# A change to a kernel

A Trainium2 kernel in raw Bass. Each change is traced through the code before it is run; then its result is given, and at the end why.

## The inputs

From the reference program:

~~~python
kernel_name = 'mk_dlrm_tower_d1_rec_r8_636a32'
~~~

The reference program's inputs, by name, type and shape:

~~~text
dense_ctx: float32 [512, 16]
ids: int32 [512, 27]
tbl_0: float32 [1250, 128]
tbl_1: float32 [12500, 128]
tbl_2: float32 [125000, 128]
tbl_3: float32 [1000, 128]
tbl_4: float32 [1000, 128]
tbl_5: float32 [1250, 128]
tbl_6: float32 [1250, 128]
tbl_7: float32 [1000, 128]
tbl_8: float32 [1000, 128]
tbl_9: float32 [1250, 128]
tbl_10: float32 [1250, 128]
tbl_11: float32 [12500, 128]
tbl_12: float32 [1000, 128]
tbl_13: float32 [1000, 128]
tbl_14: float32 [12500, 128]
tbl_15: float32 [12500, 128]
tbl_16: float32 [1000, 128]
tbl_17: float32 [1250, 128]
tbl_18: float32 [1250, 128]
tbl_19: float32 [1000, 128]
tbl_20: float32 [1000, 128]
tbl_21: float32 [1250, 128]
tbl_22: float32 [12500, 128]
tbl_23: float32 [1250, 128]
tbl_24: float32 [12500, 128]
tbl_25: float32 [1250, 128]
tbl_26: float32 [1000, 128]
W_top1: float32 [367, 512]
b_top1: float32 [512]
W_top2: float32 [512, 256]
b_top2: float32 [256]
W_top3: float32 [256, 1]
~~~

## The kernel

This version passes the check below. Lines that stand in the diff are not repeated here, as marked.

~~~python
from contextlib import ExitStack
import concourse.bass as bass
from concourse import mybir
F32 = mybir.dt.float32
F32R = mybir.dt.float32r
I32 = mybir.dt.int32
U32 = mybir.dt.uint32
ALU = mybir.AluOpType
ACT = mybir.ActivationFunctionType
P = 128
QUAD = 32
QUADS = P // QUAD
BANK = 512
TGROUP = 4
EXACT_ROWS = 4096
# ... lines 16 to 29 stand in the diff
def pair_place(lower, upper, features):
    low = low_columns(features)
    if upper > low:
        return (upper - low - 1) % QUADS, lower, (upper - low - 1) // QUADS
    return (upper - 1) // (TILES - 1), moved_row(features) + lower, (upper - 1) % (TILES - 1)
def moved_row(features):
    return features - 1 - QUADS
def slot_order(features):
    return list(PICKED) + [t for t in range(features) if t not in PICKED]
def dlrm_tower(nc, ids, ids_picked, dense, picked, gathered, w1, b1, w2, b2, w3, out):
    K = len(picked)
    F = K + len(gathered)
    CHUNKS = ids.shape[1]
    DROWS, B = dense.shape[1:]
    D = gathered[0].shape[1]
    H1 = w1.shape[2]
    H2 = w2.shape[2]
# ... lines 47 to 53 stand in the diff
    HOT = [sum(PER_ROW[:p]) for p in range(NSETS + 1)]
    MOST = max(PER_ROW)
    SET_OF = [p for p in range(NSETS) for _ in range(WIDTH[p])]
    BLOCKS = P // QUADS
# ... lines 58 to 64 stand in the diff
    PER_QUADRANT = TILES - 1
    MOVES = -(-LOW // PER_QUADRANT)
    assert 0 < LOW <= QUADS * PER_QUADRANT and MOVED + LOW <= QUAD and CHUNKS == ROWBUFS + 1 == 4
    assert w1.shape[1] == TILES
    LATE = F - QUADS
    EARLY_GROUPS = -(-(LATE - K) // TGROUP)
    GROUP_STARTS = [K + -(-(LATE - K) * q // EARLY_GROUPS) for q in range(EARLY_GROUPS + 1)] + [F]
    GROUPS = list(zip(GROUP_STARTS[:-1], GROUP_STARTS[1:]))
    NG = len(GROUPS)
# ... lines 74 to 81 stand in the diff
        def ps(name, shape):
            return ctx.enter_context(nc.psum_tensor(name, shape, F32))
        def sem(name):
# ... lines 85 to 90 stand in the diff
        w3_sb = sb("w3_sb", [P, OB2])
# ... lines 92 to 109 stand in the diff
        acc = ps("acc", [P, 4, BANK])
        wide = ps("wide", [P, 2, BANK])
        tp = ps("tp", [P, 2, TGROUP, P])
        s_ids = sem("s_ids")
        s_idsp = sem("s_idsp")
        s_w1 = sem("s_w1")
        s_w2 = sem("s_w2")
        s_small = sem("s_small")
        s_dense = sem("s_dense")
        s_y = sem("s_y")
        s_rownum = sem("s_rownum")
        s_table = [sem(f"s_table{i}") for i in range(TABLEBUFS)]
        s_gath = [[sem(f"s_gath{c}_{q}") for q in range(NG)] for c in range(CHUNKS)]
        s_zeroident = sem("s_zeroident")
        s_ident = sem("s_ident")
        s_cleared = sem("s_cleared")
        s_idsf = sem("s_idsf")
        s_chooser = sem("s_chooser")
        s_spread = sem("s_spread")
        s_wanted = sem("s_wanted")
        s_onehot = sem("s_onehot")
# ... lines 131 to 144 stand in the diff
        s_h1 = sem("s_h1")
        s_h1out = [sem(f"s_h1out{i}") for i in range(2)]
        s_h2 = sem("s_h2")
        s_h2out = [sem(f"s_h2out{i}") for i in range(2)]
        s_yacc = sem("s_yacc")
        s_yout = sem("s_yout")
        def h1_order(c):
            return (0, 1, 2, 3) if c % 2 == 0 else (2, 3, 0, 1)
        def h1_bank(o):
            return acc[:, o, 0:P]
        def h2_bank(c, o):
            return h1_bank(h1_order(c)[o])
        def y_bank(c):
            return h2_bank(c, 0)[0:1]
        def h1_done(c, o):
            return c * OB1 + h1_order(c).index(o) + 1
        def h1_left(c, o):
# ... lines 162 to 169 stand in the diff
            return c * P + s * BLOCKS + g
        def of_sample(c, s, g, a, b):
            return embT[:, sample(c, s, g):sample(c, s, g) + 1, a:b].rearrange("d o t -> d (o t)")
        def emb_out(copy, n):
            c, (a, b) = n // NG, GROUPS[n % NG]
            return copy(embT[:, c * P:(c + 1) * P, a:b], tp[:, n % 2, 0:b - a, :].rearrange("d t b -> d b t"))
        def end_out(copy, bank):
            a = LATE + HALF * bank
            return copy(embT[:, LASTC * P:(LASTC + 1) * P, a:a + HALF],
                        tp[:, bank, 0:HALF, :].rearrange("d t b -> d b t"))
        def columns_out(copy, c, h, s, rows_of, tiles):
            b0 = s * BLOCKS + h * REGION
            for j in range(QUADS):
                last = copy(pairs[QUAD * j:QUAD * j + rows_of.shape[0], c, tiles, b0:b0 + REGION],
# ... lines 184 to 205 stand in the diff
            def load_table(i):
                if i >= TABLEBUFS:
                    sp.wait_ge(s_low, i - TABLEBUFS + 1)
                k = PER_ROW[SET_OF[i]]
                rows_of = picked[i].rearrange("(p k) d -> p k d", k=k)
                cut = PR // 16 * 16
                for a, b in ((0, cut), (cut, PR)):
                    sp.dma_start(table[a:b, i % TABLEBUFS, 0:k, :], rows_of[a:b]).then_inc(s_table[i % TABLEBUFS], 16)
            sp.dma_start(idx[:, :, :], ids).then_inc(s_ids, 16)
            sp.dma_start(ids_int[:, :], ids_picked).then_inc(s_idsp, 16)
            for i in range(K):
                load_table(i)
            sp.dma_start(w3_sb[:, :], w3).then_inc(s_small, 16)
            sp.dma_start(b1_sb[:, :], b1).then_inc(s_small, 16)
            sp.dma_start(b2_sb[:, :], b2).then_inc(s_small, 16)
            sp.wait_ge(s_cleared, 1)
            for j in range(QUADS):
# ... lines 223 to 229 stand in the diff
                for j in range(MOVES):
                    u0, u1 = PER_QUADRANT * j, min(PER_QUADRANT * (j + 1), LOW)
                    at = QUAD * j + MOVED
                    sp.dma_start(pairs[at:at + u1, c, 0:u1 - u0, :],
                                 stage[0:u1, c % 2, u0:u1, :]).then_inc(s_moved[c % 2], 16)
            def store_y(c):
                sp.wait_ge(s_yout, c + 1)
# ... lines 237 to 252 stand in the diff
                                    base=0, pattern=[[-1, P]], channel_multiplier=1).then_inc(s_ident, 1)
            pool.wait_ge(s_ids, 16)
            for c in range(CHUNKS):
                if c == ROWBUFS:
                    pool.wait_ge(s_tp, NG)
                for q, (a, b) in enumerate(GROUPS):
                    for t in range(a - K, b - K):
                        pool.indirect_dma_start(
                            rows[:, c % ROWBUFS, t, :], None, gathered[t],
                            bass.IndirectOffsetOnAxis(ap=idx[:, c, t:t + 1].bitcast(U32), axis=0),
                        ).then_inc(s_gath[c][q], 16)
        @block.tensor
        def _(pe):
            def spread(p):
# ... lines 267 to 273 stand in the diff
                def times(part, t, k, start, stop):
                    return nc.tensor.matmul(acc[:, pick_bank(p, t), :], part[:, p % 2, t, k, :],
                                            onehot[:, (HOT[p] + k) % HOTBUFS, t, :], start=start, stop=stop)
                if p >= 2:
                    pe.wait_ge(s_pickout, p - 1)
                first = HIGHS_FIRST if p == 0 else 1
                for t in range(WIDTH[p]):
                    pe.wait_ge(s_high, FIRST[p] + t + 1)
                    for k in range(first):
                        if t == 0:
                            pe.wait_ge(s_onehot, HOT[p] + k + 1)
                        times(high, t, k, k == 0, False)
                for t in range(WIDTH[p]):
                    pe.wait_ge(s_low, FIRST[p] + t + 1)
                    for k in range(first):
                        last = times(low, t, k, False, False)
                        if t == WIDTH[p] - 1:
                            last.then_inc(s_used, 1)
                for k in range(first, PER_ROW[p]):
                    pe.wait_ge(s_onehot, HOT[p] + k + 1)
                    for t in range(WIDTH[p]):
# ... lines 295 to 319 stand in the diff
                if n >= 2:
                    pe.wait_ge(s_emb[n % 2], n // 2)
                for t in range(a, b):
                    last = nc.tensor.transpose(tp[:, n % 2, t - a, :], rows[:, c % ROWBUFS, t - K, :], ident[:, :])
                last.then_inc(s_tp, 1)
            def last_transposes():
                pe.wait_ge(s_gath[LASTC][NG - 1], 16 * (F - LATE))
                for t in range(LATE, F):
                    bank = (t - LATE) // HALF
                    if t == LATE + HALF * bank:
                        pe.wait_ge(s_emb[bank], (END + 1 - bank) // 2)
                    last = nc.tensor.transpose(tp[:, bank, (t - LATE) % HALF, :], rows[:, LASTC % ROWBUFS, t - K, :],
                                               ident[:, :])
                    if t == LATE + HALF * bank + HALF - 1:
# ... lines 334 to 347 stand in the diff
                for g in range(part * (REGION // 2), (part + 1) * (REGION // 2)):
                    for s in range(QUADS):
                        last = nc.tensor.matmul(products(h, columns)[QUAD * s:QUAD * s + columns, g, :],
                                                of_sample(c, s, h * REGION + g, 0, columns),
                                                of_sample(c, s, h * REGION + g, 1, columns + 1), start=True, stop=True)
                if part == 1:
                    last.then_inc(s_gram, 1)
            def late_gram(h, part):
                for e in range(2):
                    pe.wait_ge(s_embend[e], 1)
                    pe.wait_ge(s_pairs[e], REGIONS * LASTC + h + 1)
                for g in range(part * (REGION // 2), (part + 1) * (REGION // 2)):
                    for s in range(QUADS):
                        last = nc.tensor.matmul(products(h, F - LATE)[QUAD * s:QUAD * s + F - 1, g, :],
                                                of_sample(LASTC, s, h * REGION + g, 0, F - 1),
                                                of_sample(LASTC, s, h * REGION + g, LATE, F), start=True, stop=True)
                if part == 1:
                    last.then_inc(s_lategram, 1)
            def layer1_tiles(c, o, tiles):
                for r in tiles:
                    last = nc.tensor.matmul(h1_bank(o), w1_sb[:, r, o * P:(o + 1) * P], pairs[:, c, r, :],
                                            start=(r == 0), stop=(r == TILES - 1))
                if r == TILES - 1:
# ... lines 371 to 377 stand in the diff
                    pe.wait_ge(s_yout, c)
                elif o == before[1]:
                    pe.wait_ge(s_h2out[1], c)
                else:
                    pe.wait_ge(s_h1out[o % 2], h1_left(c - 1, o))
            def layer1(c, blocks):
                pe.wait_ge(s_moved[c % 2], moved_count(c))
# ... lines 385 to 390 stand in the diff
                    i = order[n]
                    pe.wait_ge(s_h1out[i % 2], h1_left(c, i))
                    for o in range(OB2):
                        if n == 0 and o == 1:
                            pe.wait_ge(s_h1out[order[1] % 2], h1_left(c, order[1]))
                        last = nc.tensor.matmul(h2_bank(c, o), w2_sb[:, i, o * P:(o + 1) * P],
                                                h1[:, c % 2, i, :], start=(n == 0), stop=(n == OB1 - 1))
                        if n == OB1 - 1:
                            last.then_inc(s_h2, 1)
            def layer3(c):
                for i in range(OB2):
                    pe.wait_ge(s_h2out[i], c + 1)
                    last = nc.tensor.matmul(y_bank(c), w3_sb[:, i:i + 1], h2[:, c % 2, i, :],
                                            start=(i == 0), stop=(i == OB2 - 1))
                last.then_inc(s_yacc, 1)
# ... lines 406 to 474 stand in the diff
            for e in range(2):
                pe.wait_ge(s_late[e], REGIONS)
            for o in h1_order(LASTC):
                layer1_tiles(LASTC, o, range(TILES - 1, TILES))
            layer2(LASTC)
            layer3(LASTC)
        @block.vector
        def _(dve):
            def one_hot(p, k):
                n = HOT[p] + k
# ... lines 485 to 491 stand in the diff
                k = PER_ROW[p]
                dve.wait_ge(s_high, i + 1)
                if p >= 2:
                    dve.wait_ge(s_used, HOT[p - 1])
                nc.vector.tensor_tensor(low[:, p % 2, t, 0:k, :], table[:, i % TABLEBUFS, 0:k, :],
                                        high[:, p % 2, t, 0:k, :].bitcast(F32), ALU.subtract).then_inc(s_low, 1)
            def transposed(n):
                dve.wait_ge(s_tp, n + 1)
                emb_out(nc.vector.tensor_copy, n).then_inc(s_emb[n % 2], 1)
            def gram_out(c, h):
# ... lines 502 to 508 stand in the diff
                        dve.wait_ge(s_h1, h1_done(c, o))
                        nc.vector.tensor_scalar(h1[:, c % 2, o, :], h1_bank(o), b1_sb[:, o:o + 1], 0.0,
                                                ALU.add, ALU.max).then_inc(s_h1out[0], 1)
            def h2_block(c):
                dve.wait_ge(s_h2, c * OB2 + 1)
                nc.vector.tensor_scalar(h2[:, c % 2, 0, :], h2_bank(c, 0), b2_sb[:, 0:1], 0.0,
                                        ALU.add, ALU.max).then_inc(s_h2out[0], 1)
            def y_row(c):
                dve.wait_ge(s_yacc, c + 1)
# ... lines 518 to 528 stand in the diff
                for k in range(hots_first):
                    one_hot(p, k)
                for t in range(WIDTH[p]):
                    split_low(FIRST[p] + t)
                for k in range(hots_first, PER_ROW[p]):
                    one_hot(p, k)
            dve.wait_ge(s_cleared, 1)
            dve.wait_ge(s_small, 48)
            gram_out(0, 0)
# ... lines 538 to 562 stand in the diff
            h1_blocks(LASTC, h1_order(LASTC))
            h2_block(LASTC)
            y_row(LASTC)
        @block.scalar
        def _(act):
            def split_high(i):
                p, t = SET_OF[i], i - FIRST[SET_OF[i]]
                k = PER_ROW[p]
                act.wait_ge(s_table[i % TABLEBUFS], 32 * (i // TABLEBUFS + 1))
                if p >= 2:
                    act.wait_ge(s_used, HOT[p - 1])
                nc.scalar.copy(high[:, p % 2, t, 0:k, :], table[:, i % TABLEBUFS, 0:k, :]).then_inc(s_high, 1)
            def wanted_out(p):
                act.wait_ge(s_spread, p + 1)
                if p >= 2:
                    act.wait_ge(s_onehot, HOT[p - 1])
                nc.scalar.copy(wanted[:, p % 2, 0:WIDTH[p], :], wide[0:PR, 0:WIDTH[p], :]).then_inc(s_wanted, 1)
            def picked_out(p):
                act.wait_ge(s_used, HOT[p + 1])
                bank = pick_bank(p, 0)
# ... lines 583 to 596 stand in the diff
            def gram_out(c, h):
# ... lines 598 to 604 stand in the diff
                        act.wait_ge(s_h1, h1_done(c, o))
                        nc.scalar.activation(h1[:, c % 2, o, :], h1_bank(o), ACT.Relu,
                                             bias=b1_sb[:, o:o + 1]).then_inc(s_h1out[1], 1)
            def h2_block(c):
                act.wait_ge(s_h2, c * OB2 + 2)
                nc.scalar.activation(h2[:, c % 2, 1, :], h2_bank(c, 1), ACT.Relu,
                                     bias=b2_sb[:, 1:2]).then_inc(s_h2out[1], 1)
            wanted_out(0)
            for t in range(WIDTH[0]):
                split_high(t)
            wanted_out(1)
# ... lines 616 to 652 stand in the diff
                act.wait_ge(s_lategram, h + 1)
                late_out(nc.scalar.copy, LASTC, h, (2, 3)).then_inc(s_late[1], 1)
            h1_blocks(LASTC, h1_order(LASTC))
            h2_block(LASTC)
def kernel(**inputs):
    import numpy as np
    import concourse.bacc as bacc
    from concourse.bass_utils import run_bass_kernel_spmd
    ids, dense, w1 = inputs["ids"], inputs["dense_ctx"], inputs["W_top1"]
    B, F = ids.shape
    h1 = w1.shape[1]
    drows = dense.shape[1] // QUADS
    order = slot_order(F)
    slot_of = {t: n for n, t in enumerate(order)}
    placed = np.zeros((QUADS, QUAD, TILES, h1), w1.dtype)
    pair = 0
    for t in range(F):
        for u in range(t + 1, F):
            lower, upper = sorted((slot_of[t], slot_of[u]))
            placed[pair_place(lower, upper, F)] = w1[pair]
            pair += 1
    placed[:, QUAD - drows:, TILES - 1] = w1[pair:].reshape(QUADS, drows, h1)
    K = len(PICKED)
    laid = {
        "ids": ids[:, order[K:]].reshape(B // P, P, F - K).transpose(1, 0, 2),
        "ids_picked": ids[:, order[:K]].T,
        "dense": dense.T.reshape(QUADS, drows, B),
        "w1": placed.reshape(P, TILES, h1),
        "b1": inputs["b_top1"].reshape(-1, P).T,
        "w2": inputs["W_top2"].reshape(h1 // P, P, -1).transpose(1, 0, 2),
        "b2": inputs["b_top2"].reshape(-1, P).T,
        "w3": inputs["W_top3"].reshape(-1, P).T,
    }
    for t in range(F):
        laid[f"tbl_{t}"] = inputs[f"tbl_{t}"]
    nc = bacc.Bacc("TRN2", target_bir_lowering=False, num_devices=1)
    arrays, ap = {}, {}
    for name, a in laid.items():
        a = np.ascontiguousarray(a)
        arrays[f"in_{name}_dram"] = a
        ap[name] = nc.dram_tensor(f"in_{name}_dram", a.shape, mybir.dt.from_np(a.dtype), kind="ExternalInput").ap()
    out = nc.dram_tensor("out_y_dram", (B // P, 1, P), F32, kind="ExternalOutput").ap()
    tables = [ap[f"tbl_{t}"] for t in order]
    dlrm_tower(nc, ap["ids"], ap["ids_picked"], ap["dense"], tables[:K], tables[K:],
               ap["w1"], ap["b1"], ap["w2"], ap["b2"], ap["w3"], out)
    r = run_bass_kernel_spmd(nc, [arrays], core_ids=[0])
    return r.results[0]["out_y_dram"].reshape(B, 1)
~~~

## The check

Each version is built for the chip and then run in the instruction-level simulator with its race detector on. The run must end, and the outputs must be finite and agree with the reference within bounds. A version can fail by a data race, a semaphore race, a deadlock, NaN or inf, wrong values, a read of memory that it has not written, or a refusal by the build. The simulator fills memory that was never written with NaN and refuses most reads of bytes that still belong to an earlier tile.

## Change 1, to the kernel above

~~~diff
--- before.py
+++ after.py
@@ -16,14 +16,14 @@
 ROWBUFS = 3
 WARMUP = 6
 WARM_AGAIN = 4
-TABLEBUFS = 4
-HOTBUFS = 10
+TABLEBUFS = 3
+HOTBUFS = 16
 HIGHS_FIRST = 4
 HOTS_FIRST = 2
 TILES = 4
 PAIR = 2
-SPLIT_LAST = True
-SETS = ((3, 4), (7, 8), (12, 13), (16, 19), (20, 26), (0,))
+HALVED = 2
+SETS = ((3, 4), (7, 8), (12, 13), (16, 19), (20, 26))
 PICKED = tuple(t for tables in SETS for t in tables)
 def low_columns(features):
     return features - 1 - QUADS * TILES
@@ -47,7 +47,7 @@
     OB1, OB2 = H1 // P, H2 // P
     PR = 125
     NSETS = len(SETS)
-    LASTSET = NSETS - 1
+    WHOLE = NSETS - HALVED
     WIDTH = [len(tables) for tables in SETS]
     FIRST = [sum(WIDTH[:p]) for p in range(NSETS)]
     PER_ROW = [picked[FIRST[p]].shape[0] // PR for p in range(NSETS)]
@@ -58,7 +58,7 @@
     REGION = 16
     REGIONS = BLOCKS // REGION
     assert D == P and B == CHUNKS * P == BANK and F <= QUAD - DROWS and OB1 == 4 and OB2 == 2
-    assert max(WIDTH) <= PAIR and PER_ROW[LASTSET] <= HOTBUFS
+    assert min(PER_ROW) == MOST and max(WIDTH) <= PAIR and HOT[NSETS] - HOT[WHOLE] <= HOTBUFS and HALVED == 2
     assert all(picked[i].shape[0] == PR * PER_ROW[SET_OF[i]] <= EXACT_ROWS for i in range(K))
     LOW = low_columns(F)
     MOVED = moved_row(F)
@@ -74,8 +74,8 @@
     END = CHUNKS * NG - 1
     LASTC = CHUNKS - 1
     HALF = (F - LATE) // 2
-    WHILE_PICKING = (1, 3, 5, 6, 8)
-    assert NG == 4 and LOW <= K and max(b - a for a, b in GROUPS) <= TGROUP and NSETS == 6
+    WHILE_PICKING = (1, 3, 5, 6, 7)
+    assert NG == 5 and LOW <= K and max(b - a for a, b in GROUPS) <= TGROUP and NSETS == 5
     with ExitStack() as ctx:
         def sb(name, shape, dt=F32, within=ctx):
             return within.enter_context(nc.sbuf_tensor(name, shape, dt))
@@ -85,6 +85,8 @@
             return ctx.enter_context(nc.semaphore(name))
         idx = sb("idx", [P, CHUNKS, F - K], I32)
         rows = sb("rows", [P, ROWBUFS, F - K, D])
+        with ExitStack() as loading:
+            ids_int = sb("ids_int", [K, B], I32, within=loading)
         embT = sb("embT", [P, B, F])
         pairs = sb("pairs", [P, CHUNKS, TILES, P])
         ident = sb("ident", [P, P])
@@ -92,18 +94,17 @@
         b1_sb = sb("b1_sb", [P, OB1])
         b2_sb = sb("b2_sb", [P, OB2])
         with ExitStack() as picking:
-            rownum = [sb(f"rownum{p}", [PR, PER_ROW[p]], within=picking) for p in (0, LASTSET)]
-            ids_int = sb("ids_int", [K, B], I32, within=picking)
+            table = sb("table", [PR, TABLEBUFS, MOST, D], within=picking)
             ids_f = sb("ids_f", [K, B], F32R, within=picking)
-            chooser = sb("chooser", [K, K, P], F32R, within=picking)
+            chooser = sb("chooser", [K, K], F32R, within=picking)
+            rownum = sb("rownum", [PR, MOST], within=picking)
             wanted = sb("wanted", [PR, 2, PAIR, B], within=picking)
-            table = sb("table", [PR, TABLEBUFS, MOST, D], within=picking)
             high = sb("high", [PR, 2, PAIR, MOST, D], F32R, within=picking)
             low = sb("low", [PR, 2, PAIR, MOST, D], F32R, within=picking)
             onehot = sb("onehot", [PR, HOTBUFS, PAIR, B], F32R, within=picking)
-        stage = sb("stage", [LOW, 2, LOW, P])
         w1_sb = sb("w1_sb", [P, TILES, H1])
         w2_sb = sb("w2_sb", [P, OB1, H2])
+        stage = sb("stage", [LOW, 2, LOW, P])
         h1 = sb("h1", [P, 2, OB1, P])
         h2 = sb("h2", [P, 2, OB2, P])
         y_sb = sb("y_sb", [1, B])
@@ -131,14 +132,15 @@
         s_high = sem("s_high")
         s_low = sem("s_low")
         s_used = sem("s_used")
-        s_lasthalf = sem("s_lasthalf")
+        s_half = sem("s_half")
         s_pickout = sem("s_pickout")
-        s_lastout = sem("s_lastout")
+        s_halfout = sem("s_halfout")
         s_tp = sem("s_tp")
         s_emb = [sem(f"s_emb{i}") for i in range(2)]
         s_embend = [sem(f"s_embend_{e}") for e in ("dve", "act")]
         s_gram = sem("s_gram")
         s_pairs = [sem(f"s_pairs_{e}") for e in ("dve", "act")]
+        s_stage = [sem(f"s_stage_{e}") for e in ("dve", "act")]
         s_lategram = sem("s_lategram")
         s_late = [sem(f"s_late_{e}") for e in ("dve", "act")]
         s_moved = [sem(f"s_moved{i}") for i in range(2)]
@@ -162,8 +164,10 @@
             return 2 * c + h1_order(c).index(o) // 2 + 1
         def moved_count(c):
             return 16 * MOVES * (c // 2 + 1)
-        def pick_bank(p, t, half=0):
-            return PAIR * ((p + half) % 2) + t
+        def pick_bank(p, t):
+            return PAIR * (p % 2) + t
+        def half_done(p, half):
+            return HALVED * half + p - WHOLE + 1
         def products(h, columns):
             return wide[:, h, 0:REGION * columns].rearrange("p (g n) -> p g n", g=REGION)
         def sample(c, s, g):
@@ -184,22 +188,25 @@
                             rows_of[:, :, j:j + QUADS * (tiles.stop - tiles.start - 1) + 1:QUADS]
                             .rearrange("p g r -> p r g"))
             return last
-        def pairs_out(copy, c, h, strips, tiles):
-            columns = LOW + QUADS * tiles
+        def stage_out(copy, c, h, s, columns):
+            b0 = s * BLOCKS + h * REGION
+            return copy(stage[:, c % 2, :, b0:b0 + REGION],
+                        products(h, columns)[QUAD * s:QUAD * s + LOW, :, 0:LOW].rearrange("p g r -> p r g"))
+        def pairs_out(copy, c, h, strips):
             for s in strips:
-                rows_of = products(h, columns)[QUAD * s:QUAD * s + columns]
-                columns_out(copy, c, h, s, rows_of[:, :, LOW:columns], slice(0, tiles))
-                b0 = s * BLOCKS + h * REGION
-                last = copy(stage[:, c % 2, :, b0:b0 + REGION],
-                            rows_of[0:LOW, :, 0:LOW].rearrange("p g r -> p r g"))
+                columns_out(copy, c, h, s, products(h, F - 1)[QUAD * s:QUAD * s + F - 1, :, LOW:F - 1], slice(0, TILES))
+                last = stage_out(copy, c, h, s, F - 1)
+            return last
+        def early_out(copy, h, strips):
+            for s in strips:
+                last = columns_out(copy, LASTC, h, s, products(h, LATE - 1)[QUAD * s:QUAD * s + LATE - 1, :, LOW:LATE - 1],
+                                   slice(0, TILES - 1))
             return last
         def late_out(copy, c, h, strips):
             for s in strips:
                 rows_of = products(h, F - LATE)[QUAD * s:QUAD * s + F - 1]
                 last = columns_out(copy, c, h, s, rows_of, slice(TILES - 1, TILES))
             return last
-        def tiles_at_once(c):
-            return TILES - 1 if SPLIT_LAST and c == LASTC else TILES
         block = ctx.enter_context(nc.Block())
         @block.sync
         def _(sp):
@@ -223,7 +230,7 @@
                 top = QUAD * (j + 1)
                 sp.dma_start(pairs[top - DROWS:top, :, TILES - 1, :],
                              dense[j].rearrange("d (c b) -> d c b", c=CHUNKS)).then_inc(s_dense, 16)
-            sp.wait_ge(s_lasthalf, 2)
+            sp.wait_ge(s_low, K)
             sp.dma_start(w1_sb[:, :, :], w1).then_inc(s_w1, 16)
             sp.dma_start(w2_sb[:, :, :], w2).then_inc(s_w2, 16)
             def move(c):
@@ -237,16 +244,18 @@
                 sp.dma_start(out[c], y_sb[0:1, c * P:(c + 1) * P]).then_inc(s_y, 16)
             for c in range(CHUNKS):
                 for e in range(2):
-                    sp.wait_ge(s_pairs[e], REGIONS * (c + 1))
+                    if c < LASTC:
+                        sp.wait_ge(s_pairs[e], REGIONS * (c + 1))
+                    else:
+                        sp.wait_ge(s_stage[e], 1)
                 move(c)
             for c in range(CHUNKS):
                 store_y(c)
             sp.wait_ge(s_y, 16 * CHUNKS)
         @block.gpsimd
         def _(pool):
-            for n, p in enumerate((0, LASTSET)):
-                nc.gpsimd.iota(rownum[n][:, :], base=0, pattern=[[1, PER_ROW[p]]], channel_multiplier=PER_ROW[p],
-                               allow_small_or_imprecise_dtypes=True).then_inc(s_rownum, 1)
+            nc.gpsimd.iota(rownum[:, :], base=0, pattern=[[1, MOST]], channel_multiplier=MOST,
+                           allow_small_or_imprecise_dtypes=True).then_inc(s_rownum, 1)
             nc.gpsimd.memset(ident[:, :], 0.0).then_inc(s_zeroident, 1)
             pool.wait_ge(s_zeroident, 1)
             nc.gpsimd.affine_select(out=ident[:, :], in_=ident[:, :], compare_op=ALU.not_equal, fill=1.0,
@@ -267,7 +276,7 @@
                 if p >= 1:
                     pe.wait_ge(s_wanted, p)
                 for t in range(WIDTH[p]):
-                    last = nc.tensor.matmul(wide[:, t, :], chooser[:, FIRST[p] + t, :], ids_f[:, :],
+                    last = nc.tensor.matmul(wide[:, t, :], chooser[:, FIRST[p] + t:FIRST[p] + t + 1].to_broadcast([K, P]), ids_f[:, :],
                                             start=True, stop=True)
                 last.then_inc(s_spread, 1)
             def pick(p):
@@ -295,25 +304,26 @@
                         times(high, t, k, False, False)
                         last = times(low, t, k, False, k == PER_ROW[p] - 1)
                     last.then_inc(s_used, 1)
-            def pick_last(half, k0, k1):
-                p = LASTSET
+            def pick_half(p, half, k0, k1):
                 cols = slice(half * (B // 2), (half + 1) * (B // 2))
-                if k0 == 0:
-                    pe.wait_ge(s_pickout, p - 1 + half)
+                if k0 == 0 and half == 0:
+                    pe.wait_ge(s_pickout, p - 1)
                     for t in range(WIDTH[p]):
                         pe.wait_ge(s_high, FIRST[p] + t + 1)
                         pe.wait_ge(s_low, FIRST[p] + t + 1)
+                if k0 == 0 and half == 1:
+                    pe.wait_ge(s_halfout, half_done(p, 0))
                 for k in range(k0, k1):
                     if half == 0:
                         pe.wait_ge(s_onehot, HOT[p] + k + 1)
                     for t in range(WIDTH[p]):
                         for part in (high, low):
-                            last = nc.tensor.matmul(acc[:, pick_bank(p, t, half), cols], part[:, p % 2, t, k, :],
+                            last = nc.tensor.matmul(acc[:, pick_bank(p, t), cols], part[:, p % 2, t, k, :],
                                                     onehot[:, (HOT[p] + k) % HOTBUFS, t, cols],
                                                     start=(k == 0 and part is high),
                                                     stop=(k == PER_ROW[p] - 1 and part is low))
                 if k1 == PER_ROW[p]:
-                    last.then_inc(s_lasthalf, 1)
+                    last.then_inc(s_half, 1)
             def transposes(n):
                 c, (a, b) = n // NG, GROUPS[n % NG]
                 pe.wait_ge(s_gath[c][n % NG], 16 * (b - a))
@@ -334,14 +344,12 @@
                         last.then_inc(s_tp, 1)
             def gram(c, h, part):
                 n = c * REGIONS + h
-                columns = LOW + QUADS * tiles_at_once(c)
-                last_group = NG * c + NG - 1
-                if tiles_at_once(c) < TILES:
-                    last_group -= 1
+                columns = F - 1 if c < LASTC else LATE - 1
+                groups = NG * (c + 1) if c < LASTC else END
                 if part == 0:
-                    pe.wait_ge(s_lastout, c // 2 + 1)
+                    pe.wait_ge(s_halfout, HALVED * (c // 2 + 1))
                     for bank in range(2):
-                        pe.wait_ge(s_emb[bank], (last_group + 2 - bank) // 2)
+                        pe.wait_ge(s_emb[bank], (groups + 1 - bank) // 2)
                     if n >= 2:
                         for e in range(2):
                             pe.wait_ge(s_pairs[e], n - 1)
@@ -371,7 +379,7 @@
                     last.then_inc(s_h1, 1)
             def bank_free(c, o):
                 if c == 0:
-                    pe.wait_ge(s_lastout, 2)
+                    pe.wait_ge(s_halfout, 2 * HALVED)
                     return
                 before = h1_order(c - 1)
                 if o == before[0]:
@@ -385,6 +393,11 @@
                 for o in blocks:
                     bank_free(c, o)
                     layer1_tiles(c, o, range(TILES))
+            def keep_busy(c, times):
+                o = h1_order(c)[0]
+                bank_free(c, o)
+                for _ in range(times):
+                    nc.tensor.matmul(h1_bank(o), ident[:, :], ident[:, :], start=True, stop=True)
             def layer2(c, steps=range(OB1)):
                 order = h1_order(c)
                 for n in steps:
@@ -406,69 +419,88 @@
             pe.wait_ge(s_ident, 1)
             for _ in range(WARMUP):
                 nc.tensor.matmul(acc[:, 0, 0:P], ident[:, :], ident[:, :], start=True, stop=True)
-            pe.wait_ge(s_chooser, K)
+            pe.wait_ge(s_chooser, 1)
             pe.wait_ge(s_idsf, 1)
             spread(0)
             for _ in range(WARM_AGAIN):
                 nc.tensor.matmul(acc[:, 0, 0:P], ident[:, :], ident[:, :], start=True, stop=True)
             spread(1)
             done = 0
-            for p in range(LASTSET):
+            for p in range(WHOLE):
                 if p >= 1:
                     spread(p + 1)
                 pick(p)
                 for n in range(done, WHILE_PICKING[p]):
                     transposes(n)
                 done = WHILE_PICKING[p]
-            last_rows = PER_ROW[LASTSET]
-            pick_last(0, 0, last_rows)
-            pick_last(1, 0, last_rows // 2)
+            spread(WHOLE + 1)
+            a, b = WHOLE, WHOLE + 1
+            pick_half(a, 0, 0, MOST)
+            transposes(5)
+            pick_half(b, 0, 0, MOST)
+            transposes(6)
+            pick_half(a, 1, 0, 2)
+            transposes(7)
+            pick_half(a, 1, 2, 4)
             gram(0, 0, 0)
-            pick_last(1, last_rows // 2, last_rows)
+            pick_half(a, 1, 4, 6)
             gram(0, 0, 1)
+            pick_half(a, 1, 6, MOST)
+            gram(0, 1, 0)
             transposes(8)
-            gram(0, 1, 0)
+            pick_half(b, 1, 0, 2)
             gram(0, 1, 1)
+            pick_half(b, 1, 2, 4)
             transposes(9)
             gram(1, 0, 0)
+            pick_half(b, 1, 4, 6)
             gram(1, 0, 1)
+            pick_half(b, 1, 6, MOST)
             gram(1, 1, 0)
+            transposes(10)
             gram(1, 1, 1)
-            transposes(10)
             pe.wait_ge(s_w1, 16)
             pe.wait_ge(s_small, 48)
             pe.wait_ge(s_dense, 16 * QUADS)
             layer1(0, h1_order(0))
             transposes(11)
             pe.wait_ge(s_w2, 16)
-            layer2(0, (0, 1))
+            layer2(0)
+            transposes(12)
+            layer3(0)
+            layer1(1, h1_order(1))
+            transposes(13)
+            transposes(14)
             gram(2, 0, 0)
-            layer2(0, (2, 3))
+            layer2(1, (0, 1))
             gram(2, 0, 1)
-            layer3(0)
-            layer1(1, h1_order(1)[0:2])
+            layer2(1, (2, 3))
             gram(2, 1, 0)
-            layer1(1, h1_order(1)[2:4])
+            layer3(1)
             gram(2, 1, 1)
-            layer2(1)
-            transposes(12)
-            layer3(1)
-            transposes(13)
+            transposes(15)
+            keep_busy(2, 8)
+            transposes(16)
+            keep_busy(2, 6)
+            transposes(17)
             layer1(2, h1_order(2))
-            transposes(14)
+            transposes(18)
             layer2(2, (0, 1))
             gram(3, 0, 0)
+            gram(3, 0, 1)
             layer2(2, (2, 3))
-            gram(3, 0, 1)
-            layer3(2)
             gram(3, 1, 0)
             gram(3, 1, 1)
             last_transposes()
+            layer3(2)
             late_gram(0, 0)
             late_gram(0, 1)
             late_gram(1, 0)
             late_gram(1, 1)
+            keep_busy(3, 6)
             pe.wait_ge(s_moved[LASTC % 2], moved_count(LASTC))
+            for e in range(2):
+                pe.wait_ge(s_pairs[e], REGIONS * CHUNKS)
             for o in h1_order(LASTC):
                 bank_free(LASTC, o)
                 layer1_tiles(LASTC, o, range(TILES - 1))
@@ -485,7 +517,7 @@
                 if n >= HOTBUFS:
                     dve.wait_ge(s_used, n - HOTBUFS + 1)
                 nc.vector.tensor_scalar(onehot[:, n % HOTBUFS, 0:WIDTH[p], :], wanted[:, p % 2, 0:WIDTH[p], :],
-                                        rownum[0 if PER_ROW[p] == PER_ROW[0] else 1][:, k:k + 1],
+                                        rownum[:, k:k + 1],
                                         None, ALU.is_equal).then_inc(s_onehot, 1)
             def split_low(i):
                 p, t = SET_OF[i], i - FIRST[SET_OF[i]]
@@ -502,7 +534,16 @@
                 dve.wait_ge(s_gram, c * REGIONS + h + 1)
                 if c >= 2 and h == 0:
                     dve.wait_ge(s_moved[c % 2], moved_count(c - 2))
-                pairs_out(nc.vector.tensor_copy, c, h, (0, 1), tiles_at_once(c)).then_inc(s_pairs[0], 1)
+                pairs_out(nc.vector.tensor_copy, c, h, (0, 1)).then_inc(s_pairs[0], 1)
+            def early_part(h):
+                dve.wait_ge(s_gram, LASTC * REGIONS + h + 1)
+                if h == 0:
+                    dve.wait_ge(s_moved[LASTC % 2], moved_count(LASTC - 2))
+                for s in (0, 1):
+                    last = stage_out(nc.vector.tensor_copy, LASTC, h, s, LATE - 1)
+                if h == REGIONS - 1:
+                    last.then_inc(s_stage[0], 1)
+                early_out(nc.vector.tensor_copy, h, (0, 1)).then_inc(s_pairs[0], 1)
             def h1_blocks(c, blocks):
                 for o in blocks:
                     if o % 2 == 0:
@@ -518,11 +559,10 @@
                 nc.vector.tensor_copy(y_sb[0:1, c * P:(c + 1) * P], y_bank(c)).then_inc(s_yout, 1)
             nc.vector.memset(pairs[:, :, :, :], 0.0).then_inc(s_cleared, 1)
             dve.wait_ge(s_ident, 1)
-            for t in range(K):
-                nc.vector.tensor_copy(chooser[:, t, :], ident[0:K, t:t + 1].to_broadcast([K, P])).then_inc(s_chooser, 1)
+            nc.vector.tensor_copy(chooser[:, :], ident[0:K, 0:K]).then_inc(s_chooser, 1)
             dve.wait_ge(s_idsp, 16)
             nc.vector.tensor_copy(ids_f[:, :], ids_int[:, :]).then_inc(s_idsf, 1)
-            dve.wait_ge(s_rownum, 2)
+            dve.wait_ge(s_rownum, 1)
             for p in range(NSETS):
                 dve.wait_ge(s_wanted, p + 1)
                 hots_first = HIGHS_FIRST if p == 0 else HOTS_FIRST
@@ -538,25 +578,27 @@
             transposed(8)
             gram_out(0, 1)
             gram_out(1, 0)
+            transposed(10)
             gram_out(1, 1)
-            transposed(10)
             h1_blocks(0, h1_order(0))
             h2_block(0)
-            gram_out(2, 0)
+            transposed(12)
             y_row(0)
             h1_blocks(1, h1_order(1))
+            transposed(14)
+            gram_out(2, 0)
+            h2_block(1)
             gram_out(2, 1)
-            h2_block(1)
-            transposed(12)
             y_row(1)
+            transposed(16)
             h1_blocks(2, h1_order(2))
-            transposed(14)
+            transposed(18)
+            early_part(0)
             h2_block(2)
-            gram_out(3, 0)
-            y_row(2)
-            gram_out(3, 1)
+            early_part(1)
             dve.wait_ge(s_tp, END + 1)
             end_out(nc.vector.tensor_copy, 0).then_inc(s_embend[0], 1)
+            y_row(2)
             for h in range(REGIONS):
                 dve.wait_ge(s_lategram, h + 1)
                 late_out(nc.vector.tensor_copy, LASTC, h, (0, 1)).then_inc(s_late[0], 1)
@@ -583,14 +625,13 @@
                 nc.scalar.copy(embT[:, :, FIRST[p]:FIRST[p] + WIDTH[p]],
                                acc[:, bank:bank + WIDTH[p], :].rearrange("d t b -> d b t"),
                                ).then_inc(s_pickout, 1)
-            def last_out(half):
-                p = LASTSET
-                act.wait_ge(s_lasthalf, half + 1)
+            def half_out(p, half):
+                act.wait_ge(s_half, half_done(p, half))
                 cols = slice(half * (B // 2), (half + 1) * (B // 2))
-                bank = pick_bank(p, 0, half)
+                bank = pick_bank(p, 0)
                 nc.scalar.copy(embT[:, cols, FIRST[p]:FIRST[p] + WIDTH[p]],
                                acc[:, bank:bank + WIDTH[p], cols].rearrange("d t b -> d b t"),
-                               ).then_inc(s_lastout, 1)
+                               ).then_inc(s_halfout, 1)
             def transposed(n):
                 act.wait_ge(s_tp, n + 1)
                 emb_out(nc.scalar.copy, n).then_inc(s_emb[n % 2], 1)
@@ -598,7 +639,16 @@
                 act.wait_ge(s_gram, c * REGIONS + h + 1)
                 if c >= 2 and h == 0:
                     act.wait_ge(s_moved[c % 2], moved_count(c - 2))
-                pairs_out(nc.scalar.copy, c, h, (2, 3), tiles_at_once(c)).then_inc(s_pairs[1], 1)
+                pairs_out(nc.scalar.copy, c, h, (2, 3)).then_inc(s_pairs[1], 1)
+            def early_part(h):
+                act.wait_ge(s_gram, LASTC * REGIONS + h + 1)
+                if h == 0:
+                    act.wait_ge(s_moved[LASTC % 2], moved_count(LASTC - 2))
+                for s in (2, 3):
+                    last = stage_out(nc.scalar.copy, LASTC, h, s, LATE - 1)
+                if h == REGIONS - 1:
+                    last.then_inc(s_stage[1], 1)
+                early_out(nc.scalar.copy, h, (2, 3)).then_inc(s_pairs[1], 1)
             def h1_blocks(c, blocks):
                 for o in blocks:
                     if o % 2 == 1:
@@ -616,37 +666,43 @@
             for t in range(WIDTH[1]):
                 split_high(FIRST[1] + t)
             done = 0
-            for p in range(LASTSET):
-                if p + 2 < NSETS:
-                    split_high(FIRST[p + 2])
-                    wanted_out(p + 2)
-                    for t in range(1, WIDTH[p + 2]):
-                        split_high(FIRST[p + 2] + t)
+            for p in range(WHOLE):
+                split_high(FIRST[p + 2])
+                wanted_out(p + 2)
+                for t in range(1, WIDTH[p + 2]):
+                    split_high(FIRST[p + 2] + t)
                 picked_out(p)
                 for n in range(done, WHILE_PICKING[p]):
                     transposed(n)
                 done = WHILE_PICKING[p]
-            last_out(0)
-            last_out(1)
+            half_out(WHOLE, 0)
+            transposed(5)
+            half_out(WHOLE + 1, 0)
+            transposed(6)
             act.wait_ge(s_cleared, 1)
             act.wait_ge(s_small, 48)
+            transposed(7)
+            half_out(WHOLE, 1)
             gram_out(0, 0)
             gram_out(0, 1)
             transposed(9)
+            half_out(WHOLE + 1, 1)
             gram_out(1, 0)
             gram_out(1, 1)
             h1_blocks(0, h1_order(0))
             transposed(11)
             h2_block(0)
+            h1_blocks(1, h1_order(1))
+            transposed(13)
             gram_out(2, 0)
-            h1_blocks(1, h1_order(1))
+            h2_block(1)
             gram_out(2, 1)
-            h2_block(1)
-            transposed(13)
+            transposed(15)
+            transposed(17)
             h1_blocks(2, h1_order(2))
+            early_part(0)
             h2_block(2)
-            gram_out(3, 0)
-            gram_out(3, 1)
+            early_part(1)
             act.wait_ge(s_tp, END + 2)
             end_out(nc.scalar.copy, 1).then_inc(s_embend[1], 1)
             for h in range(REGIONS):
~~~

### Trace

1. The hunks in order.
- Constants: TABLEBUFS 4→3, HOTBUFS 10→16, set (0,) dropped, HALVED = 2.
- WHOLE, the asserts, WHILE_PICKING, NG == 5.
- SBUF: ids_int in its own scope before embT; table first under `picking`; chooser [K,K]; one rownum; stage after w2_sb.
- Semaphores s_half, s_halfout, s_stage; half_done; stage_out, early_out.
- sync: w1/w2 wait on s_low, move(3) waits on s_stage.
- gpsimd: one iota.
- PE: broadcast chooser, pick_half, gram counts, keep_busy, new order.
- DVE and ACT: half_out, early_part, new order.

2. Sizes. K = 10. NG == 5 needs LATE-K in 13..16, and LOW = F-17 <= 10 gives F = 27. So LATE = 23, LOW = 10, MOVED = 22, HALF = 2, END = 19. GROUPS start at 10, 14, 17, 20, 23 and end at 27. The set steps 2, 4, 6, MOST and 2*MOST <= 16 point to MOST = 8, so HOT = 0, 8, 16, 24, 32, 40.

3. Does it fit? Bytes per partition: idx 272, rows 26112, embT 55296, pairs 8192, ident 512, small weights 32, table 12288, ids_f 2048, chooser 40, rownum 32, wanted 8192, high 16384, low 16384, onehot 65536. The sum is 211320. The Trainium skill's SBUF page gives about 208 KiB usable, 212992. About 1.6 KiB is left, enough for small padding. ids_int no longer adds to this peak.

4. Does embT trample ids_int? They share the first 2048 bytes. The DVE copy waits `s_idsp` and increments `s_idsf`. PE waits for it before spread(0), then come wanted, onehot and pick(0). The first embT write, picked_out(0), waits `s_used >= 8`. The chain covers the read.

5. What do w1_sb and w2_sb cover? 8192 + 4096 = 12288 bytes, exactly table. The guard is `sp.wait_ge(s_low, K)`. split_low(i) waits s_high, so both readers of all ten tables are finished. stage (10240 bytes) then lies over ids_f, chooser, rownum and wanted; h1, h2 and y_sb reach from the tail of wanted into high. gram(0,0) follows all spreads and pick_half(b,0), which waits s_onehot 40, so stage is safe. h1 is written only after layer1(0), behind every pick on PE, whose matmuls complete in program order.

6. Ring counts. Table 3 waits s_low >= 1 and table 9 waits s_low >= 7. split_low(6) needs s_used >= 16 and s_high >= 7, both reached before ACT gets to split_high(9). one_hot n = 16 waits s_used 1; n = 39 waits 24, precisely what three whole picks give. Sets 3 and 4 occupy slots 8..15 and 0..7 and nothing replaces them. High slots for p = 4 wait HOT[3] = 24.

7. Spreads are 0, 1, then 2 and 3 in the loop, then 4. ACT emits wanted_out 2, 3, 4 in its loop. spread(4) stands after transposes 3 and 4, which need s_emb[1] >= 1 and s_emb[0] >= 2; transposed(1) and (2) precede on ACT. No cycle there.

8. Can a half collide in PSUM? Set 3 uses banks 2,3 after s_pickout 2; set 4 uses banks 0,1 after s_pickout 3. half_done gives 1, 2, 3, 4 for a0, b0, a1, b1, matching PE issue order and ACT order. Half 1 waits for its own half 0 to be copied out (1 or 2). Its start clears bits in the bank, not data, and half 0 is already complete.

9. Transposes 0..18 occur once each on PE. ACT copies 0..7 and 9, 11, 13, 15, 17; DVE copies 8, 10, 12, 14, 16, 18. s_emb[0] reaches 10 and s_emb[1] reaches 9, the values last_transposes asks for. The handoff of s_emb[0] to DVE at 8 is ordered: transposes(8) waits four ACT increments. Gram counts are (3,2), (5,5), (8,7), (10,9), the exact even and odd totals. gpsimd reuses rows slot 0 after s_tp 5.

10. Does gram get its samples? Chunks 0 and 1 wait s_halfout 2, samples 0..255 of both halved sets; chunks 2 and 3 wait 4. wanted_out(4) read wide earlier on ACT than either half_out, so wide is free. Columns 26*16 = 416 fit a bank; 22*16 = 352 for chunk 3, reading slots below LATE.

11. Can move(3) race with early_out? move writes partitions 32j+22 upward in tiles 0..2. early_out writes LATE-1 = 22 partitions, 32j..32j+21. They are disjoint. stage is written before, with s_stage incremented by the last stage copy of h = 1 on each engine, whose FIFO puts h = 0 earlier. The wait `moved_count(1)` = 64 precedes reuse of slot 1. PE then waits s_moved 128 and both s_pairs at 8. Chunks 0..2 overlap rows 22..25, but wait s_pairs before moving.

12. keep_busy(2) writes bank 0 after s_h1out[0] >= 4; h2 and y of chunk 1 are in banks 2 and 3. keep_busy(3) writes bank 2 after s_h1out[0] >= 6, while chunk 2's y uses bank 0. layer1 restarts each bank with start. Nothing live is lost.

13. The tail for deadlock. transposes(17) needs transposed(15), which ACT reaches after gram_out(2,1), already issued. gram(3,0) needs 17 and 18, copied before early_part(0). layer3(2) needs both h2_block(2), placed before early_part(1). y_row(2) follows end_out, and last_transposes precedes layer3(2). late_gram needs s_embend and s_pairs 7, 8, all earlier. bank_free(3,0) needs s_yout 3, reachable. Middle trip: layer1(1) needs s_yout 1, and y_row(0) waits only behind transposed(12), whose transpose is already issued. Closed.

14. chooser as a step-0 stationary operand: dim 0 is K partitions and the later step is 0 within the row; the values are ident's 0 and 1, written by DVE and awaited with s_chooser 1. The result equals the old broadcast buffer. The Trainium skill does not say that a zero step is refused for this operand.

15. Forecast: every count and alias closes. The riskiest new access is w1_sb/w2_sb over table, closed by `sp.wait_ge(s_low, K)`; the remaining doubt is the builder's view of the broadcast operand and the tight space. A pass is expected.

Verdict before the run: it passes the check (chance of passing: 85 in 100).

### Result

The version passed the check. It also gave the right result on a Trainium2 chip.

## Why change 1 passed

A near version deadlocked:

~~~text
DeadlockException: Deadlock detected!
simulate(): machine quiescent with 29 timeline(s) still parked — deadlock:
  core 0 I-1769: parked on SemWait { wait: SyncWait { sync_type: semaphore, id: 150, ant_name: Some("s_gram"), wait_mode: sem_ge_imm, wait_value: Some(3), wait_reg: None }, receive_overhead_ns: 7 }
  core 0 I-1992: parked on SemWait { wait: SyncWait { sync_type: semaphore, id: 142, ant_name: Some("s_half"), wait_mode: sem_ge_imm, wait_value: Some(4), wait_reg: None }, receive_overhead_ns: 8 }
[cut]
~~~

From that version to this one:

~~~diff
--- before.py
+++ after.py
@@ -686,6 +686,6 @@
             gram_out(0, 0)
             gram_out(0, 1)
+            transposed(9)
             half_out(WHOLE + 1, 1)
-            transposed(9)
             gram_out(1, 0)
             gram_out(1, 1)
~~~

The order of two ACT calls in the middle of the kernel, `transposed(9)` and `half_out(WHOLE + 1, 1)`, decides it. `gram(1, 0, 0)` has `groups = NG * (c + 1)` = 10, so it waits for `s_emb[1]` >= (10+1-1)//2 = 5. The odd groups 1, 3, 5, 7 and 9 supply that, and the fifth increment is ACT's `transposed(9)`. PE issues `gram(1, 0, 0)` before `pick_half(b, 1, 4, 6)` and `pick_half(b, 1, 6, MOST)`. Only the last of these gives `s_half` its fourth increment, which `half_out(WHOLE + 1, 1)` awaits (`half_done` = 2+4-3+1 = 4).

This version has ACT run `transposed(9)` first, so PE passes the gram and reaches the pick. The near version puts `half_out(WHOLE + 1, 1)` first. ACT waits for PE's later pick, while PE waits for ACT's later copy.

The message fits: I-1992 is parked on `s_half` 4, the ACT wait. I-1769 is parked on `s_gram` 3 = 1*2+0+1, likely DVE's `gram_out(1, 0)`, a victim of the stalled gram. PE's own wait is not in the part of the message printed. The rule comes from the code: each queue passes its waits in order, and no increment may stand behind a wait that depends on it.

The trace in hindsight. The forecast was right, but the decisive order was not walked. Step 9 counted (5,5) for chunk 1 and placed copy 9 on ACT, yet never set `gram(1, 0, 0)` against `half_out(WHOLE + 1, 1)`. Step 13 tested the tail and layer1(1), so step 15's "every count and alias closes" did not rest on a check of this order, which is safe in this version. No counted number is false: 211320 bytes, the `s_emb` totals 10 and 9, `half_done` 1 to 4 and the moved counts 64 and 128 recount correctly. MOST = 8 in step 2 was inferred from the pick steps and the ring size, and the padding room in step 3 was a guess. The passing result settles the doubts about space and the broadcast stationary operand, on the chip too.

To carry over. When a change interleaves split accumulations, transposes and grams across PE and ACT queues, take each wait in the middle of the schedule, find the increment that satisfies it, and check what waits stand ahead of that increment on its own queue.
